# A change to a kernel

A Trainium2 kernel in raw Bass. Each change is traced through the code before it is run; then its result is given, and at the end why.

## The inputs

From the reference program:

~~~python
kernel_name = 'mk_cond_seq_d4_seqx_r4_7ec04a'
~~~

The reference program's inputs, by name, type and shape:

~~~text
x: float32 [4, 512, 256]
condB_gatescore: float32 [4]
itok_B_0_15: int32 [4]
itok_B_0_7: int32 [4]
itok_B_34_63: int32 [4]
fside_Bx16xSxS_0: float32 [4, 16, 512, 512]
mask_Bx1xSxS_bk0: bool [4, 1, 512, 512]
L0_cond_Wq: float32 [256, 256]
L0_cond_bq: float32 [256]
L0_cond_Wk: float32 [256, 256]
L0_cond_bk: float32 [256]
L0_cond_Wv: float32 [256, 256]
L0_cond_bv: float32 [256]
L0_cond_Wo: float32 [256, 256]
L0_cond_bo: float32 [256]
L0_cond_W1: float32 [256, 1024]
L0_cond_b1: float32 [1024]
L0_cond_W2: float32 [1024, 256]
L0_cond_b2: float32 [256]
L0_cond_gamma1: float32 [256]
L0_cond_beta1: float32 [256]
L0_cond_gamma2: float32 [256]
L0_cond_beta2: float32 [256]
L1_cond_down_W: float32 [64, 256]
L1_cond_down_b: float32 [64]
L1_cond_up_W: float32 [256, 64]
L1_cond_up_b: float32 [256]
L1_cond_expert_W: float32 [16, 64, 64]
L1_cond_expert_b: float32 [16, 64]
L1_cond_domain_emb: float32 [16, 64]
L1_cond_ln_gamma: float32 [256]
L1_cond_ln_beta: float32 [256]
L2_cond_Wi: float32 [8, 256, 1024]
L2_cond_bi: float32 [8, 1024]
L2_cond_Wo: float32 [8, 1024, 256]
L2_cond_bo: float32 [8, 256]
L2_cond_gamma: float32 [8, 256]
L2_cond_beta: float32 [8, 256]
L3_cond_W_ada: float32 [256, 512]
L3_cond_b_ada: float32 [512]
L3_cond_Wq: float32 [256, 256]
L3_cond_bq: float32 [256]
L3_cond_Wk: float32 [256, 256]
L3_cond_bk: float32 [256]
L3_cond_Wv: float32 [256, 256]
L3_cond_bv: float32 [256]
L3_cond_Wo: float32 [256, 256]
L3_cond_bo: float32 [256]
L3_cond_W1: float32 [256, 1024]
L3_cond_b1: float32 [1024]
L3_cond_W2: float32 [1024, 256]
L3_cond_b2: float32 [256]
L3_cond_g2: float32 [256]
L3_cond_beta2: float32 [256]
~~~

## The kernel

This version passes the check below. Parts that the changes do not touch are left out, as marked.

~~~python
from contextlib import ExitStack
import concourse.bass as bass
from concourse import mybir
P = 128
B, S, D, F = 4, 512, 256, 1024
H, DH = 16, 16
NT = S // P
ND = D // P
NF = F // P
A = 64
E16, E8 = 16, 8
GH = 4
NG = H // GH
HH = H // 2
UNITS = H * NT
QUADS = UNITS // GH
PT_RING = 8
BIAS_RING = 3
NEG = -1e30
PARTS_Q = 5
PARTS_K = 3
STACK = [(0, 2, 0, 0), (2, 3, 1, 0), (5, 3, 2, 0)]
ALU = mybir.AluOpType
ACT = mybir.ActivationFunctionType
AX_X = mybir.AxisListType.X
F32 = mybir.dt.float32
BF16 = mybir.dt.bfloat16
I32 = mybir.dt.int32
U8 = mybir.dt.uint8
TWO_PI = 6.283185307179586
PI_HI = 6.28125
PI_MID = round((TWO_PI - PI_HI) * 2 ** 23) / 2 ** 23
PI_LO = TWO_PI - PI_HI - PI_MID
PI_LIMIT = 3.1415925
ROUND = 12582912.0
RSQRT_MAGIC = 1597463007.0
ATTENTIONS = [(0, 0), (1, 0), (0, 1), (1, 1), (2, 0), (3, 0), (2, 1), (3, 1)]
ATT = {sl: a for a, sl in enumerate(ATTENTIONS)}
ALL_UNITS = UNITS * len(ATTENTIONS)
BIASED = {a: n for n, a in enumerate(a for a, (_, l) in enumerate(ATTENTIONS) if l == 1)}
TURN_LAG = 2
ACT_LAG = 3
VEC_LAG = 3
SUM_AT = 9
VALUES_AT = 7 + 2
SPREAD_AT = 13
SPREAD_COPY_AT = 14
NORM_AT = 15
OUT_AT = NORM_AT - 2 * GH + 1
EVENTS = []
def at(tick, engine, step, *args):
    EVENTS.append((tick, engine, step, args))
def plan_norm(t, s, k):
    at(t, "v", "stats", s, k)
    at(t + 1, "v", "rsqrt", s, k)
    at(t + 1, "v", "apply", s, k)
    if k in (3, 4, 5):
        at(t + 1, "v", "apply_late", s, k)
def plan_turn(t, s, k):
    at(t, "pe", "turn_tokens", s, k)
    at(t + 1, "v", "feature_half", s, k)
    at(t + 1, "a", "feature_half", s, k)
def plan_qkv(t, s, l):
    at(t, "pe", "qk", s, l, 0)
    at(t, "pe", "qk", s, l, 1)
    at(t + 3, "pe", "qk", s, l, 2)
    at(t + 3, "pe", "qk", s, l, 3)
    for i in range(4):
        u = t + 1 + 3 * (i // 2)
        at(u, "a", "hi", s, l, i)
        at(u + 1, "v", "rest", s, l, i)
        at(u + 1, "a", "mid", s, l, i)
        at(u + 2, "v", "lo", s, l, i)
    at(t + 4, "pe", "v", s, l, 0)
    at(t + 6, "pe", "v", s, l, 1)
    at(t + 5, "v", "v", s, l, 0)
    at(t + 7, "v", "v", s, l, 1)
def plan_ffn(t, s, f):
    for j, dt in enumerate((0, 0, 1, 2, 2, 3, 4, 4)):
        at(t + dt, "pe", "hidden", s, f, j)
        at(t + dt + 1, "a", "gelu", s, f, j)
    for i in range(NT):
        at(t + 6 + i, "pe", "ff_out", s, f, i)
    at(t + 8, "v", "ff_add", s, f, 0)
    at(t + 10, "v", "ff_add", s, f, 1)
def plan_out(t, s, l):
    for i in range(2):
        at(t + i, "pe", "project", s, l, i)
        at(t + i + 1, "v", "residual", s, l, i)
def plan_d1(t, s):
    plan_norm(t, s, 0)
    plan_turn(t + 2, s, 0)
    plan_qkv(t + 4, s, 0)
def plan_d2(t, s):
    plan_out(t, s, 0)
    plan_norm(t + 2, s, 1)
    at(t + 3, "p", "res_l0", s)
    plan_turn(t + 4, s, 1)
    plan_ffn(t + 6, s, 0)
    t += 17
    at(t, "pe", "turn_expert", s)
    plan_turn(t, s, 2)
    at(t + 1, "v", "expert", s)
    at(t + 2, "pe", "down", s)
    at(t + 2, "a", "down", s)
    at(t + 3, "pe", "expert", s)
    at(t + 3, "a", "expert", s)
    at(t + 4, "pe", "up", s)
    at(t + 4, "v", "up_add", s)
    plan_norm(t + 5, s, 3)
    t += 7
    plan_turn(t, s, 3)
    at(t + 1, "p", "res_l2", s)
    plan_ffn(t + 2, s, 1)
    t += 13
    plan_norm(t, s, 4)
    plan_norm(t + 2, s, 5)
    plan_turn(t + 4, s, 4)
    plan_qkv(t + 6, s, 1)
def plan_d3(t, s):
    plan_out(t, s, 1)
    plan_norm(t + 2, s, 6)
    at(t + 3, "p", "res_l3", s)
    plan_turn(t + 4, s, 5)
    plan_ffn(t + 6, s, 2)
    at(t + 17, "a", "store", s)
D1_LEN = 12
_t = lambda a: UNITS * a
plan_d1(-D1_LEN, 0)
at(0, "v", "setup_angles")
at(0, "a", "setup_sin")
plan_d1(4, 1)
at(20, "v", "setup_silu")
at(21, "pe", "setup")
at(22, "v", "setup_weights")
plan_d2(_t(1) + OUT_AT, 0)
plan_d2(_t(2) + OUT_AT, 1)
plan_d3(_t(3) + OUT_AT, 0)
plan_d1(_t(3) + OUT_AT + 18, 2)
plan_d3(_t(4) + OUT_AT, 1)
plan_d1(_t(4) + OUT_AT + 18, 3)
plan_d2(_t(5) + OUT_AT, 2)
plan_d2(_t(6) + OUT_AT, 3)
plan_d3(_t(7) + OUT_AT, 2)
plan_d3(_t(8) + OUT_AT, 3)
LAST = max(e[0] for e in EVENTS)
FIRST = min(e[0] for e in EVENTS)
def dense_steps(engine):
    steps = {}
    for t, e, step, args in EVENTS:
        if e == engine:
            steps.setdefault(t, []).append((step, args))
    return steps
def order(engine, step, key):
    found = sorted(((t, n, key(args)) for n, (t, e, st, args) in enumerate(EVENTS) if e == engine and st == step),
                   key=lambda x: x[:2])
    out = {}
    for _, _, k in found:
        out.setdefault(k, len(out))
    return out
TURN = order("pe", "turn_tokens", lambda a: a)
FFN = order("pe", "hidden", lambda a: a[:2])
QKV = order("pe", "qk", lambda a: a[:2])
OUTP = order("pe", "project", lambda a: a[:2])
D2 = order("pe", "down", lambda a: a[0])
D3 = order("a", "store", lambda a: a[0])
assert QKV == ATT and OUTP == ATT
LOADS_A = 12
LOADS_B = 9 + 2 * 7 + 6 + 3 + 4 + 1
PAR = 8
BIAS_TILES = QUADS * len(BIASED)
def build(nc, T, out):
    with ExitStack() as ctx:
        def sb(name, shape, dt=F32):
            return ctx.enter_context(nc.sbuf_tensor(name, shape, dt))
        def sem(name):
            return ctx.enter_context(nc.semaphore(name))
# ... lines 178 to 203 left out
        xy = [sb(f"xy{i}", [P, NT, D]) for i in range(2)]
# ... lines 205 to 207 left out
        parts = [sb(f"parts{i}", [P, 3, S], BF16) for i in range(2)]
# ... lines 209 to 226 left out
        stats = sb("stats", [P, NT, 6])
        mv = sb("mv", [P, NT, 2])
# ... lines 229 to 238 left out
        q_dram = nc.dram_tensor("q_parts", (H, PARTS_Q, DH, S), BF16).ap()
        k_dram = nc.dram_tensor("k_parts", (H, PARTS_K, DH, S), BF16).ap()
        ada_dram = nc.dram_tensor("ada_rows", (B, 2 * D), F32).ap()
        bank = [ctx.enter_context(nc.psum_tensor(f"bank{i}", [P, S], F32)) for i in range(8)]
        score_bank, turn_bank, ctx_bank, dense_bank = bank[0:2], bank[2:4], bank[4], bank[5:8]
# ... lines 244 to 268 left out
        lo_done = sem("lo_done")
        parts_out = [sem(f"parts_out{i}") for i in range(4)]
# ... lines 271 to 286 left out
        g_done = sem("g_done")
# ... lines 288 to 290 left out
        ad_psum = sem("ad_psum")
        ad_act = sem("ad_act")
        ad_wt = sem("ad_wt")
        vec = sem("vec")
# ... lines 295 to 297 left out
        def unit(U):
            a, u = divmod(U, UNITS)
            l = ATTENTIONS[a][1]
            g, t, j = u // (NT * GH), u // GH % NT, u % GH
            return a, l, g, t, j, GH * g + j, (t + 1) * P if l == 0 else S
        def bias_tile(U):
            return BIASED[U // UNITS] * QUADS + U % UNITS // GH
        def prob_of(U):
            _, l, _, _, j, _, n = unit(U)
            return prob[:, U % 3, 0:n] if l == 0 else bias[:, bias_tile(U) % BIAS_RING, j, :]
        def res_count(s, layer):
            name, n = {0: ("res_l0", 2), 2: ("res_l2", 1), 3: ("res_l3", 1)}[layer]
            total = 0
            for _, _, step, args in sorted((t, i, st, a) for i, (t, e, st, a) in enumerate(EVENTS)
                                           if e == "p" and st.startswith("res")):
                total += 2 if step == "res_l0" else 1
                if step == name and args[0] == s:
                    return total
        def load_bias(eng, n):
            a = [x for x in BIASED if BIASED[x] == n // QUADS][0]
            g, t = divmod(n % QUADS, NT)
            src = T["fside_Bx16xSxS_0"][ATTENTIONS[a][0], g * GH:(g + 1) * GH, t * P:(t + 1) * P, :]
            eng.dma_start(bias[:, n % BIAS_RING, :, :], src.rearrange("h p k -> p h k")).then_inc(bias_in[n % BIAS_RING], 16)
        @block.sync
        def _(sp):
            sp.dma_start(xy[0][:], T["x"][0].rearrange("(t p) d -> p t d", p=P)).then_inc(x_in[0], 16)
            sp.dma_start(norm_w[0][:, 0:2], T["L0_cond_gamma1"].rearrange("(c p) -> p c", p=P)).then_inc(load_a, 16)
            sp.dma_start(norm_w[0][:, 2:4], T["L0_cond_beta1"].rearrange("(c p) -> p c", p=P)).then_inc(load_a, 16)
# ... lines 326 to 329 left out
                sp.dma_start(bqk[0][:, 2 * c + 1:2 * c + 2], T["L0_cond_bk"][c * P:(c + 1) * P].unsqueeze(1)).then_inc(load_a, 16)
            sp.dma_start(wv[0][:], T["L0_cond_Wv"].rearrange("(c p) n -> p c n", p=P)).then_inc(load_a, 16)
            sp.dma_start(bv[0][:], T["L0_cond_bv"].partition_broadcast(P)).then_inc(load_a, 16)
            sp.dma_start(idx[:, 0:B], T["itok_B_0_15"].unsqueeze(0)).then_inc(load_a, 16)
            sp.dma_start(idx[:, B:2 * B], T["itok_B_0_7"].unsqueeze(0)).then_inc(load_a, 16)
            sp.dma_start(xy[1][:], T["x"][1].rearrange("(t p) d -> p t d", p=P)).then_inc(x_in[1], 16)
            def weights(n, w1_src, w2_src):
                if n:
                    sp.wait_ge(f1_psum, NF * n)
                sp.dma_start(w1[:], w1_src.rearrange("(c p) n -> p c n", p=P)).then_inc(w1_in, 16)
                if n:
                    sp.wait_ge(f2_psum, 2 * n)
                sp.dma_start(w2[:], w2_src.rearrange("(c p) n -> p c n", p=P)).then_inc(w2_in, 16)
            def stacks(s, l):
                a = ATT[s, l]
                for i in range(4):
                    c, is_k = i // 2, i % 2
                    hs = slice(c * HH, (c + 1) * HH)
                    if a:
                        sp.wait_ge(stack_in[c], 96 * a)
                    sp.wait_ge(lo_done, 4 * a + i + 1)
                    dram, n = (k_dram, PARTS_K) if is_k else (q_dram, PARTS_Q)
                    for j in range(n):
                        sp.dma_start(dram[hs, j].rearrange("h d t -> h (d t)"),
                                     parts[i % 2][:, j % 3, :]).then_inc(parts_out[i], 16)
                for c in range(2):
                    hs = slice(c * HH, (c + 1) * HH)
                    sp.wait_ge(parts_out[2 * c], 16 * PARTS_Q * (a + 1))
                    sp.wait_ge(parts_out[2 * c + 1], 16 * PARTS_K * (a + 1))
                    if a:
                        sp.wait_ge(s_psum, UNITS * (a - 1) + UNITS // 2 * (c + 1))
                    for r, k, q0, k0 in STACK:
                        rows = slice(r * DH, (r + k) * DH)
                        sp.dma_start(qs[rows, hs, :],
                                     q_dram[hs, q0:q0 + k].rearrange("h p d t -> (p d) h t")).then_inc(stack_in[c], 16)
                        sp.dma_start(ks[rows, hs, :],
                                     k_dram[hs, k0:k0 + k].rearrange("h p d t -> (p d) h t")).then_inc(stack_in[c], 16)
            def next_input(s):
                sp.wait_ge(wo_done, 2 * ATT[s - 2, 1] + 2)
                sp.dma_start(xy[s % 2][:], T["x"][s].rearrange("(t p) d -> p t d", p=P)).then_inc(x_in[s], 16)
            def block_2(s):
                if D2[s]:
                    last = [x for x in D2 if D2[x] == D2[s] - 1][0]
                    sp.wait_ge(hT_a, TURN[last, 4] + 1)
                    sp.wait_ge(hT_v, TURN[last, 4] + 1)
# ... lines 375 to 379 left out
                sp.dma_start(b1[1][:], T["L2_cond_bi"][bass.ds(e8, 1)].rearrange("a (j p) -> p (a j)", p=P)).then_inc(par_in, 16)
                for j, name in enumerate(["L2_cond_bo", "L2_cond_gamma", "L2_cond_beta"]):
                    sp.dma_start(l2row[:, j, :], T[name][bass.ds(e8, 1)].rearrange("a d -> (a d)").partition_broadcast(P)).then_inc(par_in, 16)
                if not D2[s]:
                    sp.wait_ge(ada_out, 16)
                sp.dma_start(ada[:], ada_dram[s].partition_broadcast(P)).then_inc(par_in, 16)
                if D2[s]:
                    sp.wait_ge(mask_neg, NT * D2[s])
                sp.dma_start(maskraw[:], T["mask_Bx1xSxS_bk0"][s, 0].rearrange("(t p) k -> p t k", p=P)).then_inc(mask_in, 16)
                weights(FFN[s, 1], T["L2_cond_Wi"][bass.ds(e8, 1)].rearrange("a d f -> (a d) f"),
                        T["L2_cond_Wo"][bass.ds(e8, 1)].rearrange("a d f -> (a d) f"))
            def layer_0(s):
                weights(FFN[s, 0], T["L0_cond_W1"], T["L0_cond_W2"])
            def layer_3(s):
                weights(FFN[s, 2], T["L3_cond_W1"], T["L3_cond_W2"])
# ... lines 395 to 420 left out
        def _(pool):
            n_const = [0]
            def const(ins):
                n_const[0] += 1
                ins.then_inc(consts, 1)
                pool.wait_ge(consts, n_const[0])
# ... lines 427 to 432 left out
            def late(dst, src):
                pool.dma_start(dst, src).then_inc(load_b, 16)
# ... lines 435 to 475 left out
            pool.wait_ge(setup_p, 1)
            pool.tensor_scalar(wq[1][:], wq[1][:], 0.25, None, ALU.mult).then_inc(setup_p, 1)
            pool.wait_ge(setup_p, 2)
            pool.tensor_scalar(bqk[1][:, 0:4:2], bqk[1][:, 0:4:2], 0.25, None, ALU.mult).then_inc(setup_p, 1)
            pool.wait_ge(setup_p, 3)
            pool.wait_ge(setup_v, SETUP_ADA)
            pool.dma_start(ada_dram, ada4).then_inc(ada_out, 16)
            pooled = [0]
            def res(ins):
                pooled[0] += 1
                ins.then_inc(res_pool, 1)
                pool.wait_ge(res_pool, pooled[0])
            def res_l0(s):
                pool.wait_ge(tok, NT * TURN[s, 1] + NT)
                res(pool.tensor_tensor(x1[:], x1[:], xy[s % 2][:], ALU.subtract))
                res(pool.tensor_tensor(x1[:], x1[:], b2[0][:].unsqueeze(1).broadcast_to([P, NT, D]), ALU.add))
            def res_l2(s):
                pool.wait_ge(par_in, 16 * PAR * (D2[s] + 1))
                pool.wait_ge(t_psum, TURN[s, 3] + 1)
                res(pool.tensor_tensor(xy[s % 2][:], xy[s % 2][:], l2row[:, 0:1, :].broadcast_to([P, NT, D]), ALU.add))
            def res_l3(s):
                pool.wait_ge(tok, NT * TURN[s, 5] + NT)
                res(pool.tensor_tensor(x1[:], x1[:], b2[1][:].unsqueeze(1).broadcast_to([P, NT, D]), ALU.add))
            neg = [0]
            def mask_term(s, t):
                pool.wait_ge(mask_in, 16 * (D2[s] + 1))
                neg[0] += 1
                pool.tensor_scalar(negmask[:, t, :], maskraw[:, t, :], NEG, None, ALU.mult).then_inc(mask_neg, 1)
                pool.wait_ge(mask_neg, neg[0])
            def mask_quad(n):
                pool.wait_ge(bias_in[n % BIAS_RING], 16 * (n // BIAS_RING + 1))
                b_n = bias[:, n % BIAS_RING, :, :]
                pool.tensor_tensor(b_n, b_n, negmask[:, n % NT:n % NT + 1, :].broadcast_to([P, GH, S]),
                                   ALU.add).then_inc(masked, 1)
                pool.wait_ge(masked, n + 1)
            steps, do = dense_steps("p"), {"res_l0": res_l0, "res_l2": res_l2, "res_l3": res_l3}
            for U in range(FIRST, LAST + 1):
                V = U + MASK_AHEAD
# ... lines 514 to 521 left out
        def _(act):
            def exponentials(U):
                a, l, g, t, j, hd, n = unit(U)
                u = U % UNITS
                act.wait_ge(max_done, U + 1)
                if l == 0:
                    if U >= 3:
                        act.wait_ge(pt_psum, U - 2)
                    act.activation(prob_of(U), score_bank[U % 2][:, 0:n], ACT.Exp, bias=mrow[:, a % 2, u:u + 1],
                                   accum_out=rsum[:, a % 2, u:u + 1]).then_inc(p_done, 1)
                else:
                    act.activation(prob_of(U), prob_of(U), ACT.Exp, scale=-1.0, bias=mrow[:, a % 2, u:u + 1],
                                   accum_out=rsum[:, a % 2, u:u + 1]).then_inc(p_done, 1)
            def copy(U):
                a, l, g, t, j, hd, n = unit(U)
                act.wait_ge(pt_psum, U + 1)
                if U >= PT_RING:
                    act.wait_ge(ctx_psum, (U - PT_RING) // GH + 1)
                act.activation(pT[:, U % PT_RING, 0:n // P, :],
                               turn_bank[U % 2][:, 0:n].rearrange("p (k q) -> p k q", q=P),
                               ACT.Identity).then_inc(pt_a, 1)
                if U % GH == GH - 1 and a in BIASED and bias_tile(U) + BIAS_RING < BIAS_TILES:
                    load_bias(act, bias_tile(U) + BIAS_RING)
            def spread_copy(p):
                act.wait_ge(spread_psum, p + 1)
                if p:
                    act.wait_ge(ctx_norm, p)
                act.activation(spread[:], ctx_bank[:, 2 * P:4 * P], ACT.Identity).then_inc(spread_done, 1)
            def feature_half(s, k):
                act.wait_ge(t_psum, TURN[s, k] + 1)
                w = {0: 0, 1: 1, 5: 2}.get(k)
                if w is None:
                    act.activation(hT[:, 0, :], dense_bank[0][:], ACT.Identity).then_inc(hT_a, 1)
                else:
                    act.activation(hT[:, 0, :], dense_bank[0][:], ACT.Identity, scale=norm_w[w][:, 0:1],
                                   bias=norm_w[w][:, 2:3]).then_inc(hT_a, 1)
            def hi(s, l, i):
                a = ATT[s, l]
                act.wait_ge(qk_psum, 4 * a + i + 1)
                n = PARTS_K if i % 2 else PARTS_Q
                if i >= 2:
                    act.wait_ge(parts_out[i - 2], 16 * n * (a + 1))
                elif a:
                    act.wait_ge(parts_out[i + 2], 16 * n * a)
                act.activation(parts[i % 2][:, 0, :], dense_bank[QK_BANK[i]][:], ACT.Identity,
                               bias=bqk[l][:, i:i + 1]).then_inc(hi_done, 1)
            def mid(s, l, i):
                act.wait_ge(rest_done, 4 * ATT[s, l] + i + 1)
                act.activation(parts[i % 2][:, 1, :], rest[i % 2], ACT.Identity).then_inc(mid_done, 1)
            def gelu(s, f, j):
                n = FFN[s, f]
                if n == 0 and j == 0:
                    act.wait_ge(ada_out, 16)
                if f == 1 and j == 0:
                    act.wait_ge(par_in, 16 * PAR * (D2[s] + 1))
                act.wait_ge(f1_psum, NF * n + j + 1)
                act.activation(gT[:, j, :], dense_bank[FF_BANK[j]][:], ACT.Gelu_apprx_sigmoid if f == 2 else ACT.Gelu,
                               bias=b1[f][:, j:j + 1]).then_inc(g_done, 1)
            def down(s):
                act.wait_ge(ad_psum, 5 * D2[s] + 2)
                act.activation(aT, dense_bank[0][0:A, :], ACT.Gelu, bias=down_b[:]).then_inc(ad_act, 1)
            def expert(s):
                act.wait_ge(ad_psum, 5 * D2[s] + 3)
                act.wait_ge(ad_wt, 2 * D2[s] + 2)
                act.activation(eT[0:A, :], dense_bank[1][0:A, :], ACT.Identity, bias=exp_b[:, 2:3]).then_inc(ad_act, 1)
            def store(s):
                act.wait_ge(ff_done, 2 * FFN[s, 2] + 2)
                act.dma_start(out[s].rearrange("(t p) d -> p t d", p=P), x1[:]).then_inc(stored, 16)
            def setup_sin():
                act.wait_ge(setup_v, SETUP_ANGLES)
                act.activation(sin_t[:, 14:16, :], sin_t[:, 12:14, :], ACT.Sin).then_inc(setup_a, 1)
                act.wait_ge(setup_a, 1)
                act.activation(sin_t[:, 16:18, :], sin_t[:, 14:16, :], ACT.Exp, scale=-1.0).then_inc(setup_a, 1)
# ... lines 595 to 599 left out
            for U in range(FIRST, max(LAST + 1, ALL_UNITS + NORM_AT)):
                V = U - ACT_LAG
# ... lines 602 to 605 left out
                V = U - SPREAD_COPY_AT
# ... lines 607 to 615 left out
        def _(v):
            n_setup = [0]
            def step(ins):
                n_setup[0] += 1
                ins.then_inc(setup_v, 1)
                v.wait_ge(setup_v, n_setup[0])
            count = [0]
            def link(ins):
                count[0] += 1
                ins.then_inc(vec, 1)
                v.wait_ge(vec, count[0])
            r = lambda i: sin_t[:, i, :]
            def setup_scale():
                v.wait_ge(load_a, 16 * LOADS_A)
                step(v.tensor_scalar(wq[0][:], wq[0][:], 0.25, None, ALU.mult))
                step(v.tensor_scalar(bqk[0][:, 0:4:2], bqk[0][:, 0:4:2], 0.25, None, ALU.mult))
                assert n_setup[0] == SETUP_SCALE
            def setup_angles():
                v.wait_ge(setup_p, 1)
                step(v.tensor_scalar(r(2), r(0), 0.01, None, ALU.mult))
                step(v.scalar_tensor_tensor(out=r(3), in0=r(2), scalar=-64.0, in1=r(0), op0=ALU.mult, op1=ALU.add))
                step(v.scalar_tensor_tensor(out=r(4), in0=r(2), scalar=-32.0, in1=r(3), op0=ALU.mult, op1=ALU.add))
                step(v.scalar_tensor_tensor(out=r(5), in0=r(2), scalar=-4.0, in1=r(4), op0=ALU.mult, op1=ALU.add))
                step(v.scalar_tensor_tensor(out=r(1), in0=r(5), scalar=0.01, in1=r(2), op0=ALU.mult, op1=ALU.add))
                step(v.tensor_scalar(r(2), r(1), 4000.0, None, ALU.mult))
                step(v.tensor_scalar(r(3), r(2), freq, None, ALU.mult))
                for i, quarter in ((0, 0.0), (1, 0.25)):
                    step(v.tensor_scalar(r(4), r(3), 1.0 / TWO_PI, quarter, ALU.mult, ALU.add))
                    step(v.tensor_scalar(r(5), r(4), ROUND, None, ALU.add))
                    step(v.tensor_scalar(r(6), r(5), ROUND, None, ALU.subtract))
                    step(v.scalar_tensor_tensor(out=r(7), in0=r(6), scalar=-PI_HI, in1=r(3), op0=ALU.mult, op1=ALU.add))
                    step(v.scalar_tensor_tensor(out=r(8), in0=r(6), scalar=-PI_MID, in1=r(7), op0=ALU.mult, op1=ALU.add))
                    step(v.scalar_tensor_tensor(out=r(9), in0=r(6), scalar=-PI_LO, in1=r(8), op0=ALU.mult, op1=ALU.add))
                    step(v.tensor_scalar(r(10), r(9), quarter * TWO_PI, PI_LIMIT, ALU.add, ALU.min))
                    step(v.tensor_scalar(r(12 + i), r(10), -PI_LIMIT, None, ALU.max))
                assert n_setup[0] == SETUP_ANGLES
            def setup_silu():
                v.wait_ge(setup_a, 2)
                step(v.tensor_scalar(sin_t[:, 18:20, :], sin_t[:, 16:18, :], 1.0, None, ALU.add))
                step(v.reciprocal(sin_t[:, 20:22, :], sin_t[:, 18:20, :]))
                step(v.tensor_tensor(sin_t[:, 22:24, :], sin_t[:, 20:22, :], sin_t[:, 14:16, :], ALU.mult))
                assert n_setup[0] == SETUP_SILU
            def setup_weights():
                v.wait_ge(setup_t, 3)
                step(v.tensor_tensor(ada4, dense_bank[0][0:B, :], b_ada, ALU.add))
                step(v.tensor_scalar(ada4[:, 0:D], ada4[:, 0:D], 1.0, None, ALU.add))
                assert n_setup[0] == SETUP_ADA
                step(v.tensor_copy(down_t[:], dense_bank[1][:, 0:ND * A].rearrange("p (c a) -> p c a", a=A)))
                step(v.tensor_copy(up_t[0:A, :], dense_bank[2][0:A, 0:D]))
                assert n_setup[0] == SETUP_V
            def state(s, k):
                return x1 if k in (1, 6) else xy[s % 2]
            def stats_of(s, k):
                if k == 0:
                    v.wait_ge(x_in[s], 16)
                for t in range(NT):
                    count[0] += 1
                    v.bn_stats(stats[:, t, :], state(s, k)[:, t, :]).then_inc(vec, 1)
                v.wait_ge(vec, count[0])
                for t in range(NT):
                    count[0] += 1
                    v.bn_aggr(mv[:, t, :], stats[:, t, :]).then_inc(vec, 1)
                v.wait_ge(vec, count[0])
            def rsqrt(s, k):
                var, bits, guess, sq = nwt[:, 0, :], nwt[:, 1, :], rstd[:], nwt[:, 2, :]
                link(v.tensor_scalar(var, mv[:, :, 1], 1e-12 if k == 4 else 1e-5, None, ALU.add))
                link(v.tensor_scalar(bits.bitcast(I32), var.bitcast(I32), 1, None, ALU.logical_shift_right))
                link(v.tensor_scalar(guess.bitcast(I32), bits.bitcast(I32), -1.0, RSQRT_MAGIC, ALU.mult, ALU.add))
                for _ in range(3):
                    link(v.tensor_tensor(sq, guess, guess, ALU.mult))
                    link(v.scalar_tensor_tensor(out=bits, in0=sq, scalar=-0.5, in1=var, op0=ALU.mult, op1=ALU.mult))
                    link(v.scalar_tensor_tensor(out=guess, in0=bits, scalar=1.5, in1=guess, op0=ALU.add, op1=ALU.mult))
            def norm_rows(k):
                return {3: (ln1[:, 0, :], ln1[:, 1, :]), 4: (l2row[:, 1, :], l2row[:, 2, :]),
                        5: (ada[:, 0:D], ada[:, D:2 * D])}[k]
            def apply(s, k):
                if k in (0, 1, 6):
                    for t in range(NT):
                        v.tensor_scalar(h[:, t, :], state(s, k)[:, t, :], mv[:, t, 0:1], rstd[:, t:t + 1],
                                        ALU.subtract, ALU.mult).then_inc(tok, 1)
                else:
                    y = xy[s % 2]
                    if k == 4:
                        v.wait_ge(par_in, 16 * PAR * (D2[s] + 1))
                    for t in range(NT):
                        count[0] += 1
                        v.scalar_tensor_tensor(out=y[:, t, :], in0=y[:, t, :], scalar=mv[:, t, 0:1], in1=norm_rows(k)[0],
                                               op0=ALU.subtract, op1=ALU.mult).then_inc(vec, 1)
                    v.wait_ge(vec, count[0])
            def apply_late(s, k):
                y = xy[s % 2]
                for t in range(NT):
                    ins = v.scalar_tensor_tensor(out=y[:, t, :], in0=y[:, t, :], scalar=rstd[:, t:t + 1],
                                                 in1=norm_rows(k)[1], op0=ALU.mult, op1=ALU.add)
                    if k == 4:
                        count[0] += 1
                        ins.then_inc(vec, 1)
                    else:
                        ins.then_inc(tok, 1)
                if k == 4:
                    v.wait_ge(vec, count[0])
            def feature_half(s, k):
                v.wait_ge(t_psum, TURN[s, k] + 1)
                w = {0: 0, 1: 1, 5: 2}.get(k)
                if w is None:
                    v.tensor_copy(hT[:, 1, :], dense_bank[1][:]).then_inc(hT_v, 1)
                else:
                    v.tensor_scalar(hT[:, 1, :], dense_bank[1][:], norm_w[w][:, 1:2], norm_w[w][:, 3:4],
                                    ALU.mult, ALU.add).then_inc(hT_v, 1)
            def rest_of(s, l, i):
                v.wait_ge(hi_done, 4 * ATT[s, l] + i + 1)
                v.scalar_tensor_tensor(out=rest[i % 2], in0=dense_bank[QK_BANK[i]][:], scalar=bqk[l][:, i:i + 1],
                                       in1=parts[i % 2][:, 0, :], op0=ALU.add, op1=ALU.subtract).then_inc(rest_done, 1)
            def lo(s, l, i):
                v.wait_ge(mid_done, 4 * ATT[s, l] + i + 1)
                v.tensor_tensor(parts[i % 2][:, 2, :], rest[i % 2], parts[i % 2][:, 1, :],
                                ALU.subtract).then_inc(lo_done, 1)
            def values_out(s, l, i):
                a = ATT[s, l]
                if a < 2:
                    v.wait_ge(consts, CONSTS)
                v.wait_ge(v_psum, 2 * a + i + 1)
                for t in (2 * i, 2 * i + 1):
                    v.tensor_tensor(va[a % 2][:, t, :, 0:DH],
                                    dense_bank[V_BANK[i]][:, (t % 2) * D:(t % 2 + 1) * D].rearrange("p (h d) -> p h d", d=DH),
                                    bv[l][:].rearrange("p (h d) -> p h d", d=DH), ALU.add).then_inc(v_done, 1)
            def pairs(psum):
                return psum[:].rearrange("p (t d) -> p t d", d=D)
            def residual(s, l, i):
                if i == 0 and l == 0 and D3_BEFORE[s]:
                    v.wait_ge(stored, 16 * D3_BEFORE[s])
                if i == 0 and l == 1 and D3[s]:
                    v.wait_ge(stored, 16 * D3[s])
                v.wait_ge(wo_psum, 2 * ATT[s, l] + i + 1)
                tt = slice(2 * i, 2 * i + 2)
                link(v.tensor_tensor(x1[:, tt, :], pairs(dense_bank[i]), xy[s % 2][:, tt, :], ALU.add))
                v.tensor_tensor(x1[:, tt, :], x1[:, tt, :], bo[l][:].unsqueeze(1).broadcast_to([P, 2, D]),
                                ALU.add).then_inc(wo_done, 1)
                v.wait_ge(wo_done, 2 * ATT[s, l] + i + 1)
            def ff_add(s, f, i):
                n, tt = FFN[s, f], slice(2 * i, 2 * i + 2)
                if i == 0:
                    v.wait_ge(res_pool, res_count(s, (0, 2, 3)[f]))
                v.wait_ge(f2_psum, 2 * n + i + 1)
                psum = pairs(dense_bank[FF_OUT_BANK[i]])
                dst = xy[s % 2] if f == 1 else x1
                v.tensor_tensor(dst[:, tt, :], psum, dst[:, tt, :], ALU.add).then_inc(ff_done, 1)
                v.wait_ge(ff_done, 2 * n + i + 1)
                if f == 0:
                    for t in (2 * i, 2 * i + 1):
                        v.scalar_tensor_tensor(out=xy[s % 2][:, t, :], in0=x1[:, t, :], scalar=gate[:, s:s + 1],
                                               in1=xy[s % 2][:, t, :], op0=ALU.mult, op1=ALU.add).then_inc(tok, 1)
                        v.wait_ge(tok, NT * TURN[s, 2] + t + 1)
            def expert(s):
                v.wait_ge(ad_psum, 5 * D2[s] + 1)
                v.tensor_copy(exp_wt[:], dense_bank[2][0:A, 0:A]).then_inc(ad_wt, 1)
                v.wait_ge(par_in, 16 * PAR * (D2[s] + 1))
                v.tensor_tensor(exp_b[:, 2:3], exp_b[:, 0:1], exp_b[:, 1:2], ALU.add).then_inc(ad_wt, 1)
            def up_add(s):
                for i in range(2):
                    v.wait_ge(ad_psum, 5 * D2[s] + 4 + i)
                    tt = slice(2 * i, 2 * i + 2)
                    link(v.tensor_tensor(xy[s % 2][:, tt, :], pairs(dense_bank[UP_BANK[i]]), xy[s % 2][:, tt, :], ALU.add))
            def maxima(U):
                a, l, g, t, j, hd, n = unit(U)
                m = mrow[:, a % 2, U % UNITS:U % UNITS + 1]
                if l == 0:
                    v.wait_ge(s_psum, U + 1)
                    v.tensor_reduce(m, score_bank[U % 2][:, 0:n], AX_X, ALU.max, negate=True).then_inc(max_done, 1)
                else:
                    if j == 0:
                        v.wait_ge(masked, bias_tile(U) + 1)
                    v.wait_ge(s_psum, U + 1)
                    v.tensor_tensor_reduce(out=prob_of(U), in0=score_bank[U % 2][:], in1=prob_of(U), scale=-1.0,
                                           scalar=3e38, op0=ALU.add, op1=ALU.min, accum_out=m).then_inc(max_done, 1)
            def copy(U):
                a, l, g, t, j, hd, n = unit(U)
                v.wait_ge(pt_psum, U + 1)
                if U >= PT_RING:
                    v.wait_ge(ctx_psum, (U - PT_RING) // GH + 1)
                v.tensor_copy(pT[:, U % PT_RING, 0:n // P, :],
                              turn_bank[U % 2][:, 0:n].rearrange("p (k q) -> p k q", q=P)).then_inc(pt_v, 1)
            def invert(p):
                a, u = p // (QUADS // 2), p % (QUADS // 2) * 2 * GH
                v.wait_ge(p_done, 2 * GH * (p + 1))
                link(v.reciprocal(rinv[:], rsum[:, a % 2, u:u + 2 * GH]))
                if p:
                    v.wait_ge(spread_psum, p)
                v.tensor_copy(rwide[:].rearrange("p w (j r) -> p (w j) r", r=32),
                              rinv[:].unsqueeze(2).broadcast_to([P, 2 * GH, 32])).then_inc(inv_done, 1)
            def normalize(p):
                a, w = p // (QUADS // 2), p % (QUADS // 2) * 2
                g, t = divmod(w, NT)
                if w == 0 and a:
                    v.wait_ge(wo_psum, 2 * a)
                v.wait_ge(spread_done, p + 1)
                v.tensor_tensor(ctxn[:, g, t * P:(t + 2) * P], ctx_bank[:, 0:2 * P], spread[:], ALU.mult).then_inc(ctx_norm, 1)
            steps = dense_steps("v")
            do = {"stats": stats_of, "rsqrt": rsqrt, "apply": apply, "apply_late": apply_late,
                  "feature_half": feature_half, "rest": rest_of, "lo": lo, "v": values_out, "residual": residual,
                  "ff_add": ff_add, "expert": expert, "up_add": up_add, "setup_angles": setup_angles,
                  "setup_silu": setup_silu, "setup_weights": setup_weights}
            setup_scale()
            for U in range(FIRST, max(LAST + 1, ALL_UNITS + NORM_AT + 1)):
                V = U - VEC_LAG
                if 0 <= V < ALL_UNITS and V % 2 == 0:
                    copy(V)
                if 0 <= U < ALL_UNITS:
                    maxima(U)
                V = U - SUM_AT
                if 0 <= V < ALL_UNITS and V % (2 * GH) == 0:
                    invert(V // (2 * GH))
                V = U - NORM_AT
# ... lines 829 to 835 left out
        def _(pe):
            def dense_banks_free(upto):
                if upto["qkv"]:
                    pe.wait_ge(v_done, 4 * upto["qkv"])
                if upto["ffn"]:
                    pe.wait_ge(ff_done, 2 * upto["ffn"])
                if upto["out"]:
                    pe.wait_ge(wo_done, 2 * upto["out"])
                if upto["turn"]:
                    pe.wait_ge(hT_a, upto["turn"])
                    pe.wait_ge(hT_v, upto["turn"])
            issued = {"qkv": 0, "ffn": 0, "out": 0, "turn": 0}
            def turn_tokens(s, k):
                dense_banks_free(issued)
                src = h if k in (0, 1, 5) else xy[s % 2]
                for t in range(NT):
                    pe.wait_ge(tok, NT * TURN[s, k] + t + 1)
                    for c in range(ND):
                        mm = pe.transpose(dense_bank[c][:, t * P:(t + 1) * P], src[:, t, c * P:(c + 1) * P], ident[:])
                mm.then_inc(t_psum, 1)
                issued["turn"] += 1
            def hT_ready(s, k):
                pe.wait_ge(hT_a, TURN[s, k] + 1)
                pe.wait_ge(hT_v, TURN[s, k] + 1)
            def qk(s, l, i):
                if i == 0:
                    hT_ready(s, 0 if l == 0 else 4)
                if l == 1 and i == 0:
                    pe.wait_ge(setup_p, 3)
                if i == 3:
                    pe.wait_ge(rest_done, 4 * ATT[s, l] + 1)
                w, c0 = (wk[l] if i % 2 else wq[l]), (i // 2) * P
                for c in range(ND):
                    mm = pe.matmul(dense_bank[QK_BANK[i]][:], w[:, c, c0:c0 + P], hT[:, c, :], start=c == 0, stop=c == ND - 1)
                mm.then_inc(qk_psum, 1)
            def v_rows(s, l, i):
                pe.wait_ge(rest_done, 4 * ATT[s, l] + i + 2)
                for t in (2 * i, 2 * i + 1):
                    for c in range(ND):
                        mm = pe.matmul(dense_bank[V_BANK[i]][:, (t % 2) * D:(t % 2 + 1) * D], hT[:, c, t * P:(t + 1) * P],
                                       wv[l][:, c, :], start=c == 0, stop=c == ND - 1)
                mm.then_inc(v_psum, 1)
                if i == 1:
                    issued["qkv"] += 1
            def project(s, l, i):
                if i == 0:
                    dense_banks_free(issued)
                    pe.wait_ge(ctx_norm, QUADS // 2 * (ATT[s, l] + 1))
                for t in (2 * i, 2 * i + 1):
                    for g in range(NG):
                        mm = pe.matmul(dense_bank[i][:, (t % 2) * D:(t % 2 + 1) * D], ctxn[:, g, t * P:(t + 1) * P],
                                       wo[l][:, g, :], start=g == 0, stop=g == NG - 1)
                mm.then_inc(wo_psum, 1)
                if i == 1:
                    issued["out"] += 1
            def hidden(s, f, j):
                n = FFN[s, f]
                if j == 0:
                    hT_ready(s, (1, 3, 5)[f])
                    pe.wait_ge(w1_in, 16 * (n + 1))
                if j >= 3:
                    pe.wait_ge(g_done, NF * n + j - 2)
                for c in range(ND):
                    mm = pe.matmul(dense_bank[FF_BANK[j]][:], w1[:, c, j * P:(j + 1) * P], hT[:, c, :],
                                   start=c == 0, stop=c == ND - 1)
                mm.then_inc(f1_psum, 1)
            def ff_out(s, f, t):
                n = FFN[s, f]
                if t == 0:
                    pe.wait_ge(g_done, NF * (n + 1))
                    pe.wait_ge(w2_in, 16 * (n + 1))
                for j in range(NF):
                    mm = pe.matmul(dense_bank[FF_OUT_BANK[t // 2]][:, (t % 2) * D:(t % 2 + 1) * D],
                                   gT[:, j, t * P:(t + 1) * P], w2[:, j, :], start=j == 0, stop=j == NF - 1)
                if t % 2:
                    mm.then_inc(f2_psum, 1)
                if t == NT - 1:
                    issued["ffn"] += 1
            def turn_expert(s):
                pe.wait_ge(par_in, 16 * PAR * (D2[s] + 1))
                pe.wait_ge(ff_done, 2 * FFN[s, 0] + 2)
                pe.transpose(dense_bank[2][0:A, 0:A], exp_w[:], ident[0:A, 0:A]).then_inc(ad_psum, 1)
            def down(s):
                hT_ready(s, 2)
                if not D2[s]:
                    pe.wait_ge(setup_v, SETUP_V)
                for c in range(ND):
                    mm = pe.matmul(dense_bank[0][0:A, :], down_t[:, c, :], hT[:, c, :], start=c == 0, stop=c == ND - 1)
                mm.then_inc(ad_psum, 1)
            def expert(s):
                pe.wait_ge(ad_act, 2 * D2[s] + 1)
                pe.wait_ge(ad_wt, 2 * D2[s] + 1)
                pe.matmul(dense_bank[1][0:A, :], exp_wt[:], aT, start=True, stop=True).then_inc(ad_psum, 1)
            def up(s):
                pe.wait_ge(ad_act, 2 * D2[s] + 2)
                for t in range(NT):
                    mm = pe.matmul(dense_bank[UP_BANK[t // 2]][:, (t % 2) * D:(t % 2 + 1) * D], eT[:, t * P:(t + 1) * P],
                                   up_t[:], start=True, stop=True)
                    if t % 2:
                        mm.then_inc(ad_psum, 1)
            def setup():
                dense_banks_free(issued)
# ... lines 938 to 948 left out
            def scores(U):
                a, l, g, t, j, hd, n = unit(U)
                if U % (UNITS // 2) == 0:
                    pe.wait_ge(stack_in[hd // HH], 96 * (a + 1))
                if U >= 2:
                    pe.wait_ge(p_done if unit(U - 2)[1] == 0 else max_done, U - 1)
                mm = pe.matmul(score_bank[U % 2][:, 0:n], qs[:, hd, t * P:(t + 1) * P], ks[:, hd, 0:n],
                               start=True, stop=l == 1)
                if l == 0:
                    mm = pe.matmul(score_bank[U % 2][:, n - P:n], identb[:], causal[:], start=False, stop=True)
                mm.then_inc(s_psum, 1)
            def copied(U):
                pe.wait_ge(pt_v, (U + 1) // 2)
                if U // 2:
                    pe.wait_ge(pt_a, U // 2)
            def turn(U):
                a, l, g, t, j, hd, n = unit(U)
                pe.wait_ge(p_done, U + 1)
                if U >= 2:
                    copied(U - 1)
                for k in range(n // P):
                    mm = pe.transpose(turn_bank[U % 2][:, k * P:(k + 1) * P], prob_of(U)[:, k * P:(k + 1) * P], ident[:])
                mm.then_inc(pt_psum, 1)
            def values(w):
                a, l, g, t, _, _, n = unit(GH * w)
                copied(GH * (w + 1))
                if w % QUADS == 0:
                    pe.wait_ge(v_done, 4 * (a + 1))
                if w % 2 == 0 and w:
                    pe.wait_ge(ctx_norm, w // 2)
                for k in range(n // P):
                    for j in range(GH):
                        mm = pe.matmul(ctx_bank[32 * j:32 * (j + 1), w % 2 * P:(w % 2 + 1) * P], va[a % 2][:, k, GH * g + j, :],
                                       pT[:, (GH * w + j) % PT_RING, k, :], start=k == 0, stop=k == n // P - 1)
                mm.then_inc(ctx_psum, 1)
            def spread_sums(p):
                pe.wait_ge(inv_done, p + 1)
                if p:
                    pe.wait_ge(spread_done, p)
                for w in range(2):
                    mm = pe.transpose(ctx_bank[:, (2 + w) * P:(3 + w) * P], rwide[:, w, :], ident[:])
                mm.then_inc(spread_psum, 1)
# ... lines 991 to 996 left out
            for U in range(FIRST, max(LAST + 1, ALL_UNITS + NORM_AT + 1)):
# ... lines 998 to 1001 left out
                V = U - TURN_LAG
                if 0 <= V < ALL_UNITS:
                    turn(V)
                V = U - VALUES_AT
                if 0 <= V < ALL_UNITS and V % GH == 0:
                    values(V // GH)
                V = U - SPREAD_AT
# ... lines 1009 to 1012 left out
QK_BANK = (2, 0, 1, 2)
V_BANK = (0, 1)
FF_BANK = (2, 0, 1, 2, 0, 1, 2, 0)
FF_OUT_BANK = (1, 2)
UP_BANK = (2, 0)
MASK_AHEAD = 4
CONST_WO = 4
CONSTS = CONST_WO + 7
SETUP_SCALE = 2
SETUP_ANGLES = SETUP_SCALE + 5 + 2 + 2 * 8
SETUP_SILU = SETUP_ANGLES + 3
SETUP_ADA = SETUP_SILU + 2
SETUP_V = SETUP_ADA + 2
D3_BEFORE = {s: sum(1 for x in D3 if D3[x] < len(D3) and OUTP[x, 1] < OUTP[s, 0]) for s in range(B)}
_NAMES = ["x", "condB_gatescore", "itok_B_0_15", "itok_B_0_7", "itok_B_34_63", "fside_Bx16xSxS_0", "mask_Bx1xSxS_bk0"]
# ... lines 1028 to 1031 left out
def kernel(**inputs):
# ... lines 1033 to 1041 left out
    T = {n: nc.dram_tensor("in_" + n, a.shape, mybir.dt.from_np(a.dtype), kind="ExternalInput").ap()
         for n, a in arrays.items()}
    out = nc.dram_tensor("out_0", (B, S, D), F32, kind="ExternalOutput").ap()
# ... lines 1045 to 1048 left out
~~~

## The check

Each version is built for the chip and then run in the instruction-level simulator with its race detector on. The run must end, and the outputs must be finite and agree with the reference within bounds. A version can fail by a data race, a semaphore race, a deadlock, NaN or inf, wrong values, a read of memory that it has not written, or a refusal by the build. The simulator fills memory that was never written with NaN and refuses most reads of bytes that still belong to an earlier tile.

## Change 1, to the kernel above

~~~diff
--- before.py
+++ after.py
@@ -51,11 +51,17 @@
 def at(tick, engine, step, *args):
     EVENTS.append((tick, engine, step, args))
 def plan_norm(t, s, k):
-    at(t, "v", "stats", s, k)
-    at(t + 1, "v", "rsqrt", s, k)
-    at(t + 1, "v", "apply", s, k)
+    at(t, "v", "stats", s, k, 1)
+    at(t + 1, "v", "rsqrt", s, k, 0)
+    at(t + 2, "v", "rsqrt", s, k, 1)
     if k in (3, 4, 5):
-        at(t + 1, "v", "apply_late", s, k)
+        at(t + 1, "v", "apply", s, k, 0)
+        at(t + 2, "v", "apply", s, k, 1)
+        at(t + 3, "v", "apply_late", s, k, 0)
+        at(t + 3 + (k == 4), "v", "apply_late", s, k, 1)
+    else:
+        at(t + 3, "v", "apply", s, k, 0)
+        at(t + 3, "v", "apply", s, k, 1)
 def plan_turn(t, s, k):
     at(t, "pe", "turn_tokens", s, k)
     at(t + 1, "v", "feature_half", s, k)
@@ -75,29 +81,33 @@
     at(t + 6, "pe", "v", s, l, 1)
     at(t + 5, "v", "v", s, l, 0)
     at(t + 7, "v", "v", s, l, 1)
-def plan_ffn(t, s, f):
-    for j, dt in enumerate((0, 0, 1, 2, 2, 3, 4, 4)):
+def plan_ffn(t, s, f, k):
+    for j, (dt, da) in enumerate(zip((0, 0, 1, 2, 2, 4, 4, 4), (1, 1, 3, 3, 3, 5, 5, 5))):
         at(t + dt, "pe", "hidden", s, f, j)
-        at(t + dt + 1, "a", "gelu", s, f, j)
+        at(t + da, "a", "gelu", s, f, j)
     for i in range(NT):
         at(t + 6 + i, "pe", "ff_out", s, f, i)
     at(t + 8, "v", "ff_add", s, f, 0)
+    if k is not None:
+        at(t + 8, "v", "stats", s, k, 0)
     at(t + 10, "v", "ff_add", s, f, 1)
-def plan_out(t, s, l):
+def plan_out(t, s, l, k):
     for i in range(2):
         at(t + i, "pe", "project", s, l, i)
         at(t + i + 1, "v", "residual", s, l, i)
+    at(t + 1, "v", "stats", s, k, 0)
 def plan_d1(t, s):
-    plan_norm(t, s, 0)
-    plan_turn(t + 2, s, 0)
-    plan_qkv(t + 4, s, 0)
+    at(t, "v", "stats", s, 0, 0)
+    plan_norm(t + 1, s, 0)
+    plan_turn(t + 5, s, 0)
+    plan_qkv(t + 7, s, 0)
 def plan_d2(t, s):
-    plan_out(t, s, 0)
+    plan_out(t, s, 0, 1)
     plan_norm(t + 2, s, 1)
-    at(t + 3, "p", "res_l0", s)
-    plan_turn(t + 4, s, 1)
-    plan_ffn(t + 6, s, 0)
-    t += 17
+    at(t + 5, "p", "res_l0", s)
+    plan_turn(t + 6, s, 1)
+    plan_ffn(t + 8, s, 0, None)
+    t += 19
     at(t, "pe", "turn_expert", s)
     plan_turn(t, s, 2)
     at(t + 1, "v", "expert", s)
@@ -106,25 +116,28 @@
     at(t + 3, "pe", "expert", s)
     at(t + 3, "a", "expert", s)
     at(t + 4, "pe", "up", s)
-    at(t + 4, "v", "up_add", s)
+    at(t + 4, "v", "up_add", s, 0)
+    at(t + 4, "v", "stats", s, 3, 0)
+    at(t + 5, "v", "up_add", s, 1)
     plan_norm(t + 5, s, 3)
-    t += 7
+    t += 9
     plan_turn(t, s, 3)
     at(t + 1, "p", "res_l2", s)
-    plan_ffn(t + 2, s, 1)
-    t += 13
+    plan_ffn(t + 2, s, 1, 4)
+    t += 12
     plan_norm(t, s, 4)
-    plan_norm(t + 2, s, 5)
-    plan_turn(t + 4, s, 4)
-    plan_qkv(t + 6, s, 1)
+    at(t + 3, "v", "stats", s, 5, 0)
+    plan_norm(t + 4, s, 5)
+    plan_turn(t + 8, s, 4)
+    plan_qkv(t + 10, s, 1)
 def plan_d3(t, s):
-    plan_out(t, s, 1)
+    plan_out(t, s, 1, 6)
     plan_norm(t + 2, s, 6)
-    at(t + 3, "p", "res_l3", s)
-    plan_turn(t + 4, s, 5)
-    plan_ffn(t + 6, s, 2)
-    at(t + 17, "a", "store", s)
-D1_LEN = 12
+    at(t + 5, "p", "res_l3", s)
+    plan_turn(t + 6, s, 5)
+    plan_ffn(t + 8, s, 2, None)
+    at(t + 19, "a", "store", s)
+D1_LEN = 15
 _t = lambda a: UNITS * a
 plan_d1(-D1_LEN, 0)
 at(0, "v", "setup_angles")
@@ -136,9 +149,9 @@
 plan_d2(_t(1) + OUT_AT, 0)
 plan_d2(_t(2) + OUT_AT, 1)
 plan_d3(_t(3) + OUT_AT, 0)
-plan_d1(_t(3) + OUT_AT + 18, 2)
+plan_d1(_t(3) + OUT_AT + 20, 2)
 plan_d3(_t(4) + OUT_AT, 1)
-plan_d1(_t(4) + OUT_AT + 18, 3)
+plan_d1(_t(4) + OUT_AT + 20, 3)
 plan_d2(_t(5) + OUT_AT, 2)
 plan_d2(_t(6) + OUT_AT, 3)
 plan_d3(_t(7) + OUT_AT, 2)
@@ -665,46 +678,47 @@
                 assert n_setup[0] == SETUP_V
             def state(s, k):
                 return x1 if k in (1, 6) else xy[s % 2]
-            def stats_of(s, k):
+            def stats_of(s, k, i):
                 if k == 0:
                     v.wait_ge(x_in[s], 16)
-                for t in range(NT):
+                for t in (2 * i, 2 * i + 1):
                     count[0] += 1
                     v.bn_stats(stats[:, t, :], state(s, k)[:, t, :]).then_inc(vec, 1)
-                v.wait_ge(vec, count[0])
-                for t in range(NT):
-                    count[0] += 1
-                    v.bn_aggr(mv[:, t, :], stats[:, t, :]).then_inc(vec, 1)
-                v.wait_ge(vec, count[0])
-            def rsqrt(s, k):
+            def rsqrt(s, k, i):
                 var, bits, guess, sq = nwt[:, 0, :], nwt[:, 1, :], rstd[:], nwt[:, 2, :]
-                link(v.tensor_scalar(var, mv[:, :, 1], 1e-12 if k == 4 else 1e-5, None, ALU.add))
-                link(v.tensor_scalar(bits.bitcast(I32), var.bitcast(I32), 1, None, ALU.logical_shift_right))
-                link(v.tensor_scalar(guess.bitcast(I32), bits.bitcast(I32), -1.0, RSQRT_MAGIC, ALU.mult, ALU.add))
-                for _ in range(3):
+                if i == 0:
+                    v.wait_ge(vec, count[0])
+                    for t in range(NT):
+                        count[0] += 1
+                        v.bn_aggr(mv[:, t, :], stats[:, t, :]).then_inc(vec, 1)
+                    v.wait_ge(vec, count[0])
+                    link(v.tensor_scalar(var, mv[:, :, 1], 1e-12 if k == 4 else 1e-5, None, ALU.add))
+                    link(v.tensor_scalar(bits.bitcast(I32), var.bitcast(I32), 1, None, ALU.logical_shift_right))
+                    link(v.tensor_scalar(guess.bitcast(I32), bits.bitcast(I32), -1.0, RSQRT_MAGIC, ALU.mult, ALU.add))
+                for _ in range(1 + i):
                     link(v.tensor_tensor(sq, guess, guess, ALU.mult))
                     link(v.scalar_tensor_tensor(out=bits, in0=sq, scalar=-0.5, in1=var, op0=ALU.mult, op1=ALU.mult))
                     link(v.scalar_tensor_tensor(out=guess, in0=bits, scalar=1.5, in1=guess, op0=ALU.add, op1=ALU.mult))
             def norm_rows(k):
                 return {3: (ln1[:, 0, :], ln1[:, 1, :]), 4: (l2row[:, 1, :], l2row[:, 2, :]),
                         5: (ada[:, 0:D], ada[:, D:2 * D])}[k]
-            def apply(s, k):
+            def apply(s, k, i):
                 if k in (0, 1, 6):
-                    for t in range(NT):
+                    for t in (2 * i, 2 * i + 1):
                         v.tensor_scalar(h[:, t, :], state(s, k)[:, t, :], mv[:, t, 0:1], rstd[:, t:t + 1],
                                         ALU.subtract, ALU.mult).then_inc(tok, 1)
                 else:
                     y = xy[s % 2]
                     if k == 4:
                         v.wait_ge(par_in, 16 * PAR * (D2[s] + 1))
-                    for t in range(NT):
+                    for t in (2 * i, 2 * i + 1):
                         count[0] += 1
                         v.scalar_tensor_tensor(out=y[:, t, :], in0=y[:, t, :], scalar=mv[:, t, 0:1], in1=norm_rows(k)[0],
                                                op0=ALU.subtract, op1=ALU.mult).then_inc(vec, 1)
-                    v.wait_ge(vec, count[0])
-            def apply_late(s, k):
+            def apply_late(s, k, i):
                 y = xy[s % 2]
-                for t in range(NT):
+                v.wait_ge(vec, count[0])
+                for t in (2 * i, 2 * i + 1):
                     ins = v.scalar_tensor_tensor(out=y[:, t, :], in0=y[:, t, :], scalar=rstd[:, t:t + 1],
                                                  in1=norm_rows(k)[1], op0=ALU.mult, op1=ALU.add)
                     if k == 4:
@@ -771,11 +785,10 @@
                 v.tensor_copy(exp_wt[:], dense_bank[2][0:A, 0:A]).then_inc(ad_wt, 1)
                 v.wait_ge(par_in, 16 * PAR * (D2[s] + 1))
                 v.tensor_tensor(exp_b[:, 2:3], exp_b[:, 0:1], exp_b[:, 1:2], ALU.add).then_inc(ad_wt, 1)
-            def up_add(s):
-                for i in range(2):
-                    v.wait_ge(ad_psum, 5 * D2[s] + 4 + i)
-                    tt = slice(2 * i, 2 * i + 2)
-                    link(v.tensor_tensor(xy[s % 2][:, tt, :], pairs(dense_bank[UP_BANK[i]]), xy[s % 2][:, tt, :], ALU.add))
+            def up_add(s, i):
+                v.wait_ge(ad_psum, 5 * D2[s] + 4 + i)
+                tt = slice(2 * i, 2 * i + 2)
+                link(v.tensor_tensor(xy[s % 2][:, tt, :], pairs(dense_bank[UP_BANK[i]]), xy[s % 2][:, tt, :], ALU.add))
             def maxima(U):
                 a, l, g, t, j, hd, n = unit(U)
                 m = mrow[:, a % 2, U % UNITS:U % UNITS + 1]
@@ -902,9 +915,10 @@
             def ff_out(s, f, t):
                 n = FFN[s, f]
                 if t == 0:
-                    pe.wait_ge(g_done, NF * (n + 1))
                     pe.wait_ge(w2_in, 16 * (n + 1))
                 for j in range(NF):
+                    if t == 0 and j in (0, 6, 7):
+                        pe.wait_ge(g_done, NF * n + max(6, j + 1))
                     mm = pe.matmul(dense_bank[FF_OUT_BANK[t // 2]][:, (t % 2) * D:(t % 2 + 1) * D],
                                    gT[:, j, t * P:(t + 1) * P], w2[:, j, :], start=j == 0, stop=j == NF - 1)
                 if t % 2:
~~~

### Trace

1. The diff, hunk by hunk.
 - `plan_norm`: stats split into halves, rsqrt into parts 0 and 1 over two ticks, apply and apply_late into halves up to t+3 or t+4. Touches `stats`, `mv`, `nwt`, `rstd`, `h`, `xy`, `vec`, `tok`.
 - `plan_ffn`: new ticks for hidden j=5 and for the gelus; optional stats half 0. Touches dense banks, `gT`, `g_done`.
 - `plan_out`: stats half 0 after residual 0. Touches `x1`.
 - `plan_d1`, `plan_d2`, `plan_d3`: later turns, ffns, qkv and store; `D1_LEN` 15; d1 of sequences 2 and 3 at +20.
 - `stats_of`, `rsqrt`, `apply`, `apply_late`: a half index; bn_aggr moves into rsqrt part 0; the vec wait moves.
 - `up_add`: one half per call.
 - `ff_out`: g_done waits at j = 0, 6, 7.

2. Does the moved vec wait still order stats before bn_aggr? `stats_of` increments `vec` and `count[0]` without waiting. `rsqrt` with i == 0 opens with `v.wait_ge(vec, count[0])`, a total over every increment issued so far, so both halves have completed. bn_aggr is followed by its own wait. All vec increments come from Vector and each wait asks for the whole count. Closed. Newton trips: `range(1 + i)` gives 1 + 2 = 3, as before.

3. Does a half read its source before it is written? For k=1, EVENTS append order at t+1 is residual 0, then stats 0; `residual` ends with a wait on `wo_done`. Residual 1 and stats 1 share t+2 in that order. For k=3, up_add 0 (a `link`) precedes stats 0, and up_add 1 precedes stats 1. For k=4, stats 0 follows ff_add 0, which waits on `ff_done`; ff_add 1 is at the tick of `plan_norm(t, s, 4)` and was appended earlier. Closed.

4. Norms 4 and 5 overlap: with t the tick of norm 4, apply_late(4,0) is at t+3, followed by stats(5,0) on tiles 0,1; apply_late for k == 4 ends with the vec wait. apply_late(4,1) at t+4 precedes stats(5,1). rsqrt(5,0) rewrites `mv` and `rstd` at t+5, after apply_late(4,1) has been waited for. Closed. apply writes `y` in place with `mv`, and apply_late starts with `v.wait_ge(vec, count[0])`, so that read-after-write, which the Trainium skill's Vector page says needs a semaphore, has its wait.

5. `tok` order: for k in 0, 1, 6 halves 0 and 1 are both at t+3, tiles 0 to 3 in order. k = 3 and 5 likewise in apply_late. Turns come one tick later: d1 norm at t+1, apply t+4, turn t+5; d2 norm 1 at t+2, apply t+5, turn t+6; norm 3 ends one tick before turn 3; norm 5 at t+4 ends t+7, turn at t+8. Closed.

6. FFN: hidden j waits `g_done` ≥ NF*n + j - 2. Hidden 3 and 4 at dt 2 need gelus 0 and 1, at da 1. Hidden 5, 6, 7 at dt 4 need gelus 2, 3, 4, at da 3. The last gelus are at 5 and ff_out 0 at 6. `ff_out` t=0 writes bank 1, last used by hidden 5, read by gelu 5; the j=0 wait is max(6,1)=6, so gelu 5 is complete. j=6 waits for 7 and j=7 for 8, before reading those rows of `gT`. Bank 2 (hidden 6) is written only at t=2, after count 8. Closed.

7. Do the longer chains still meet the attention they feed? `OUT_AT` = 15 - 8 + 1 = 8 and UNITS = 64. `plan_d2(_t(1) + OUT_AT, 0)` starts at 72. Then t += 19 gives 91, += 9 gives 100, += 12 gives 112, and `plan_qkv(t + 10, s, 1)` starts at 122. Before the change it was 72 + 17 + 7 + 13 + 6 = 115.
 In `plan_qkv`, for i = 2, 3: u = 122 + 1 + 3 = 126, so hi at 126, rest and mid at 127, `lo` at u + 2 = 128. Before the change lo was at 121.
 The attention fed is (0, 1), ATT = 2, whose first unit is U = 2 * 64 = 128.

8. Who needs that lo? `stacks(0, 1)` on Sync loops i = 0..3 with `sp.wait_ge(lo_done, 4 * a + i + 1)`; the last asks for 12. Only afterwards does it issue the loads that increment `stack_in[0]`. Each attention adds 6 DMAs of 16 = 96, so 96 * 3 = 288 cannot be reached before lo_done = 12.
 On Tensor, `scores(128)`: 128 % 32 == 0, head 0, so `pe.wait_ge(stack_in[hd // HH], 96 * (a + 1))` is `stack_in[0]` ≥ 288. Only then does `s_psum` reach 129, since `scores` is the printed place that increments it.

9. Where is lo(0, 1, 3) in Vector's program? The loop at U = 128 runs `copy(V)` where V is even, then `if 0 <= U < ALL_UNITS: maxima(U)`, then invert, then `V = U - NORM_AT` and lines left out. `steps` is not used between the loop header and `maxima(U)`, so the dispatch of the dense steps stands in the left-out lines, after `maxima`. That tick U runs the steps planned for U is read from `range(FIRST, ...)` and from `steps.setdefault(t, [])`.
 `maxima(128)` has l == 1: it waits `masked`, then `v.wait_ge(s_psum, U + 1)` = 129.
 So lo at tick 128 is behind `maxima(128)`, which waits on `scores(128)`, which waits on `stack_in[0]`, which waits on Sync's `lo_done` ≥ 12, which needs lo(0, 1, 3). Vector's queue is in order by the Trainium skill's Vector pages, so nothing passes the blocked wait. The cycle is closed.

10. Could an earlier lo satisfy the count? lo_done before this is 8 from attentions 0 and 1, plus lo i = 0, 1 at 122 + 1 + 2 = 125, giving 10. The i = 2, 3 increments are both at tick 128. No other lo runs: `plan_d1` of sequence 2 starts at 192 + 28. The count stays at 10.

11. Other chains, briefly. d1 at -15 starts qkv at -8, lo at -2: ahead of U = 0. d1 at 4 starts qkv at 11, lo at 17: ahead of 64. d1 at 220 starts qkv at 227, lo at 233: ahead of 256. The other d2 runs have the same 50-tick offset, so their lo also falls on 192, 384 and 448, the first unit of each.

12. Weighing: arithmetic, buffers and semaphores of the split norms close. The schedule of d2 grew by 7 ticks, exactly using up the room, and the last lo lands on the tick whose maxima needs it. The stop is certain on every schedule, given dense steps after maxima at the same tick. The forecast is a hang at unit 128, with Vector, Tensor and Sync waiting on each other.

Verdict before the run: it deadlocks (chance of passing: 5 in 100).

### Result

The version deadlocked.

~~~text
DeadlockException: Deadlock detected!
simulate(): machine quiescent with 14 timeline(s) still parked — deadlock:
  Core 0: PE waits for SP, SP waits for DVE, DVE waits for PE.
  Core 0: PE is stuck at I-9426 (EventSemaphore, just before kernel.py:969): stack_in0 (Sem135) is 192 and must be >= 288. SP I-229 (DMACopy, kernel.py:376) would add 16, but comes 10 instructions after I-216, where SP is stuck; 35 more instructions would add to it.
  Core 0: SP is stuck at I-216 (DMACopy, kernel.py:366): lo_done (Sem130) is 10 and must be >= 11. DVE I-4739 (TensorTensor, kernel.py:745) would add 1, but comes 2 instructions after I-4737, where DVE is stuck; 21 more instructions would add to it.
  Core 0: DVE is stuck 
~~~

## Trying a fix

Steps 7 to 10 found it. `stack_in0` at 192 of 288 is PE at `scores(128)`; `lo_done` at 10 of 11 is SP at i = 2; both missing `lo` steps share tick 128. The DVE line is cut. Norms 4 and 5 must return one tick, which the trailing second half of norm 4 can supply.

~~~diff
--- before.py
+++ after.py
@@ -59,5 +59,5 @@
         at(t + 2, "v", "apply", s, k, 1)
         at(t + 3, "v", "apply_late", s, k, 0)
-        at(t + 3 + (k == 4), "v", "apply_late", s, k, 1)
+        at(t + 3, "v", "apply_late", s, k, 1)
     else:
         at(t + 3, "v", "apply", s, k, 0)
@@ -128,7 +128,7 @@
     plan_norm(t, s, 4)
     at(t + 3, "v", "stats", s, 5, 0)
-    plan_norm(t + 4, s, 5)
-    plan_turn(t + 8, s, 4)
-    plan_qkv(t + 10, s, 1)
+    plan_norm(t + 3, s, 5)
+    plan_turn(t + 7, s, 4)
+    plan_qkv(t + 9, s, 1)
 def plan_d3(t, s):
     plan_out(t, s, 1, 6)
~~~

`plan_qkv` now starts at 121 and both last `lo` steps fall on 127, before `maxima(128)`; the other three d2 runs gain the same tick. At t + 3 the append order is both `apply_late` halves of norm 4, then both stats halves of norm 5, so the waits still cover the data. The turn stays one tick after the last `tok`. The margin is a single tick, and the left-out dispatch lines or a hidden second fault could still break it. Chance of passing: 86 in 100.

The patched version passed the check.

The run confirms that both last `lo` steps at tick 127 end the hang, and no second fault showed; the patched version was not run on a chip. The patch cures the fault by returning one tick and adds no wait. It gives up the spread of norm 4's `apply_late` over two ticks, and both stats halves of norm 5 now share a tick. The margin stays one tick at units 128, 192, 384 and 448. The try says that norms 4 and 5 "must" return the tick, which is too strict: a tick returned anywhere in `plan_d2` before its `plan_qkv` moves both last `lo` steps as far, provided that the data order in that place still holds. No other place was run.

## Why change 1 failed

The rule that decides the case: a step that a unit's scores wait for, here through Sync's `stacks`, must stand before that unit's `maxima` in Vector's program, because nothing passes a parked wait. It comes from the waits in the code and from the Trainium skill's account of the Vector queue as in order. Before the change, `lo` at tick 121 stood 7 ticks ahead. A chip, with the same waits and in-order queue, would hang too (not run).

The trace in hindsight. The forecast was right and for the right cause. Steps 7 to 10 decided it.

Steps 9 and 12 rested on left-out lines for the dense dispatch. The message fits their reading, since I-4739 comes after the parked DVE instruction, and the patched version passed once the two steps stood one tick earlier. The later ticks 192, 384 and 448 recount correctly, but the failing run never reached them.

To carry over. When a change delays steps in a tick schedule, recompute the last producer's tick against the first tick whose consumer waits for it on the same in-order engine. Also check whether an intermediate queue waits for all parts before it releases the first half.
